# First-layer messages moved into the sort block, on TensorE and ScalarE through one PSUM bank

A Trainium2 kernel in raw Bass, reviewed for correctness before it was run.

## The reference

~~~python
import numpy as np
import jax
import jax.numpy as jnp
def _softmax(x, axis=-1):
    return jax.nn.softmax(x, axis=axis)
def _gelu(x):
    return jax.nn.gelu(x, approximate=True)
def _silu(x):
    return jax.nn.silu(x)
def _sigmoid(x):
    return jax.nn.sigmoid(x)
def _layernorm(x, axis=-1, eps=1e-05):
    m = jnp.mean(x, axis=axis, keepdims=True)
    v = jnp.var(x, axis=axis, keepdims=True)
    return (x - m) / jnp.sqrt(v + eps)
def _scatter_add(tgt, idx, src, axis=0):
    return tgt.at[idx].add(src)
def _segment_sum(src, seg, n):
    return jax.ops.segment_sum(src, seg, n)
kernel_name = 'mk_gnn_resnorm_d2_gnn_r8_d932fc'
def setup_inputs(seed: int=0):
    np.random.seed(seed)
    _w = jnp.asarray
    def _rec_inputs():
        import jax
        import jax.numpy as jnp
        _gk = jax.random.key(seed)
        x = -0.0003713 + 1 * jax.random.normal(jax.random.fold_in(_gk, 1), (12500, 128), jnp.float32)
        _s = jax.random.randint(jax.random.fold_in(_gk, 2), (100000,), 0, 12500, jnp.int32)
        _d = jax.random.randint(jax.random.fold_in(_gk, 3), (100000,), 0, 12500, jnp.int32)
        _loop = jnp.arange(12500, dtype=jnp.int32)
        src = jnp.concatenate([_s, _d, _loop])
        dst = jnp.concatenate([_d, _s, _loop])
        _o = jnp.argsort(dst, stable=True)
        src = src[_o]
        dst = dst[_o]
        edge_type_9 = jax.random.randint(jax.random.fold_in(_gk, 12), (212500,), 0, 9, jnp.int32)
        return (x, src, dst, edge_type_9)
    x, src, dst, edge_type_9 = _rec_inputs()
    def _L0_gnn_setup():
        import jax, jax.numpy as jnp
        import numpy as np
        N_NODES = 12500
        N_EDGES = 75000
        H = 128
        NUM_STEPS = 5
        key = jax.random.key(seed)
        ks = jax.random.split(key, 8)
        s = 0.05
        return {'x': jax.random.normal(ks[0], (N_NODES, H), dtype=jnp.float32), 'edge_index': jax.random.randint(ks[1], (2, N_EDGES), 0, N_NODES, dtype=jnp.int64), 'W_msg': jax.random.normal(ks[2], (H, H), dtype=jnp.float32) * s, 'b_msg': jax.random.normal(ks[3], (H,), dtype=jnp.float32) * s, 'W_ih': jax.random.normal(ks[4], (3 * H, H), dtype=jnp.float32) * s, 'W_hh': jax.random.normal(ks[5], (3 * H, H), dtype=jnp.float32) * s, 'b_ih': jax.random.normal(ks[6], (3 * H,), dtype=jnp.float32) * s, 'b_hh': jax.random.normal(ks[7], (3 * H,), dtype=jnp.float32) * s}
    _L0_gnn_all = _L0_gnn_setup()
    _L0_gnn_in = {k: v for k, v in _L0_gnn_all.items() if k in ('W_msg', 'b_msg', 'W_ih', 'W_hh', 'b_ih', 'b_hh')}
    del _L0_gnn_all
    def _L1_gnn_setup():
        import jax, jax.numpy as jnp
        import numpy as np
        NUM_EDGE_TYPES = 8
        HIDDEN = 128
        N_NODES = 6250
        N_EDGES = 75000
        def _gru_cell(x, h, W_ih, W_hh, b_ih, b_hh):
            H = h.shape[-1]
            gi = x @ W_ih.T + b_ih
            gh = h @ W_hh.T + b_hh
            i_r, i_z, i_n = (gi[:, :H], gi[:, H:2 * H], gi[:, 2 * H:])
            h_r, h_z, h_n = (gh[:, :H], gh[:, H:2 * H], gh[:, 2 * H:])
            r = jax.nn.sigmoid(i_r + h_r)
            z = jax.nn.sigmoid(i_z + h_z)
            n = jnp.tanh(i_n + r * h_n)
            return (1.0 - z) * n + z * h
        key = jax.random.key(seed)
        ks = jax.random.split(key, 10)
        H = HIDDEN
        h = jax.random.normal(ks[0], (N_NODES, H), dtype=jnp.float32)
        edge_index = jax.random.randint(ks[1], (2, N_EDGES), 0, N_NODES, dtype=jnp.int32)
        edge_type = jax.random.randint(ks[2], (N_EDGES,), 0, NUM_EDGE_TYPES + 1, dtype=jnp.int32)
        s = 1.0 / np.sqrt(H)
        W_msg = jax.random.uniform(ks[3], (H, H), jnp.float32, -s, s)
        b_msg = jax.random.uniform(ks[4], (H,), jnp.float32, -s, s)
        edge_embed = jax.random.normal(ks[5], (NUM_EDGE_TYPES + 1, H), dtype=jnp.float32)
        W_ih = jax.random.uniform(ks[6], (3 * H, H), jnp.float32, -s, s)
        W_hh = jax.random.uniform(ks[7], (3 * H, H), jnp.float32, -s, s)
        b_ih = jax.random.uniform(ks[8], (3 * H,), jnp.float32, -s, s)
        b_hh = jax.random.uniform(ks[9], (3 * H,), jnp.float32, -s, s)
        return {'h': h, 'edge_index': edge_index, 'edge_type': edge_type, 'num_nodes': N_NODES, 'W_msg': W_msg, 'b_msg': b_msg, 'edge_embed': edge_embed, 'W_ih': W_ih, 'W_hh': W_hh, 'b_ih': b_ih, 'b_hh': b_hh}
    _L1_gnn_all = _L1_gnn_setup()
    _L1_gnn_in = {k: v for k, v in _L1_gnn_all.items() if k in ('W_msg', 'b_msg', 'edge_embed', 'W_ih', 'W_hh', 'b_ih', 'b_hh')}
    del _L1_gnn_all
    return {'x': x, 'src': src, 'dst': dst, 'edge_type_9': edge_type_9, 'L0_gnn_W_msg': _L0_gnn_in['W_msg'], 'L0_gnn_b_msg': _L0_gnn_in['b_msg'], 'L0_gnn_W_ih': _L0_gnn_in['W_ih'], 'L0_gnn_W_hh': _L0_gnn_in['W_hh'], 'L0_gnn_b_ih': _L0_gnn_in['b_ih'], 'L0_gnn_b_hh': _L0_gnn_in['b_hh'], 'L1_gnn_W_msg': _L1_gnn_in['W_msg'], 'L1_gnn_b_msg': _L1_gnn_in['b_msg'], 'L1_gnn_edge_embed': _L1_gnn_in['edge_embed'], 'L1_gnn_W_ih': _L1_gnn_in['W_ih'], 'L1_gnn_W_hh': _L1_gnn_in['W_hh'], 'L1_gnn_b_ih': _L1_gnn_in['b_ih'], 'L1_gnn_b_hh': _L1_gnn_in['b_hh']}
def reference(x, src, dst, edge_type_9, L0_gnn_W_msg, L0_gnn_b_msg, L0_gnn_W_ih, L0_gnn_W_hh, L0_gnn_b_ih, L0_gnn_b_hh, L1_gnn_W_msg, L1_gnn_b_msg, L1_gnn_edge_embed, L1_gnn_W_ih, L1_gnn_W_hh, L1_gnn_b_ih, L1_gnn_b_hh):
    import jax
    import jax.numpy as jnp
    def _L0_gnn_ref(x, edge_index, W_msg, b_msg, W_ih, W_hh, b_ih, b_hh):
        import jax, jax.numpy as jnp
        import numpy as np
        N_NODES = 12500
        N_EDGES = 75000
        H = 128
        NUM_STEPS = 5
        num_nodes = x.shape[0]
        row, col = (edge_index[0], edge_index[1])
        def step(h, _):
            messages = h[col] @ W_msg.T + b_msg
            agg = jax.ops.segment_sum(messages, row, num_segments=num_nodes)
            gi = agg @ W_ih.T + b_ih
            gh = h @ W_hh.T + b_hh
            i_r, i_z, i_n = jnp.split(gi, 3, axis=-1)
            h_r, h_z, h_n = jnp.split(gh, 3, axis=-1)
            r = jax.nn.sigmoid(i_r + h_r)
            z = jax.nn.sigmoid(i_z + h_z)
            n = jnp.tanh(i_n + r * h_n)
            h_new = (1.0 - z) * n + z * h
            return (h_new, None)
        h, _ = jax.lax.scan(step, x, None, length=NUM_STEPS)
        return h
    def _L1_gnn_ref(h, edge_index, edge_type, num_nodes, W_msg, b_msg, edge_embed, W_ih, W_hh, b_ih, b_hh):
        import jax, jax.numpy as jnp
        import numpy as np
        NUM_EDGE_TYPES = 8
        HIDDEN = 128
        N_NODES = 6250
        N_EDGES = 75000
        def _gru_cell(x, h, W_ih, W_hh, b_ih, b_hh):
            H = h.shape[-1]
            gi = x @ W_ih.T + b_ih
            gh = h @ W_hh.T + b_hh
            i_r, i_z, i_n = (gi[:, :H], gi[:, H:2 * H], gi[:, 2 * H:])
            h_r, h_z, h_n = (gh[:, :H], gh[:, H:2 * H], gh[:, 2 * H:])
            r = jax.nn.sigmoid(i_r + h_r)
            z = jax.nn.sigmoid(i_z + h_z)
            n = jnp.tanh(i_n + r * h_n)
            return (1.0 - z) * n + z * h
        src = edge_index[0]
        dst = edge_index[1]
        src_h = h[src] @ W_msg.T + b_msg
        emb = edge_embed[jnp.clip(edge_type, 0, NUM_EDGE_TYPES)]
        msg = src_h + emb
        messages = jax.ops.segment_sum(msg, dst, num_segments=num_nodes)
        h_new = _gru_cell(messages, h[:num_nodes], W_ih, W_hh, b_ih, b_hh)
        result = jnp.zeros_like(h).at[:num_nodes].set(h_new)
        return result
    edge_index = jnp.stack([src, dst])
    x = _layernorm(x + _L0_gnn_ref(x, edge_index, L0_gnn_W_msg, L0_gnn_b_msg, L0_gnn_W_ih, L0_gnn_W_hh, L0_gnn_b_ih, L0_gnn_b_hh), axis=-1)
    x = _layernorm(x + _L1_gnn_ref(x, edge_index, edge_type_9, 12500, L1_gnn_W_msg, L1_gnn_b_msg, L1_gnn_edge_embed, L1_gnn_W_ih, L1_gnn_W_hh, L1_gnn_b_ih, L1_gnn_b_hh), axis=-1)
    return x
_drawn_inputs = setup_inputs
def setup_inputs(seed=0):
    import zlib
    import numpy as np
    out = dict(_drawn_inputs(seed))
    spreads = {}
    factors = {'L1_gnn_b_ih': 7.033, 'L1_gnn_b_hh': 8.0}
    for name, (base, spread) in spreads.items():
        noise = np.random.default_rng([zlib.crc32(name.encode()), seed]).standard_normal(out[name].shape)
        drawn = base * np.exp(spread * noise) if base else spread * noise
        out[name] = jnp.asarray(drawn.astype(out[name].dtype))
    for name, factor in factors.items():
        out[name] = (out[name] * factor).astype(out[name].dtype)
    return out
~~~

## The kernel before

This version passed the check below.

Parts that the change does not touch are left out, as marked.

~~~python
from contextlib import ExitStack
import concourse.bass as bass
from concourse import mybir
ALU = mybir.AluOpType
ACT = mybir.ActivationFunctionType
AX = mybir.AxisListType
F32 = mybir.dt.float32
F16 = mybir.dt.float16
F8 = mybir.dt.float8e4
I32 = mybir.dt.int32
U32 = mybir.dt.uint32
NODES = 12500
EDGES = 212500
H = 128
TYPES = 9
TC = 12
NT = 125
NTILES = NODES // NT
WT = 4
WN = NT * WT
WINDOWS = NODES // WN
EC = 125
CHUNKS = EDGES // EC
STEPS = 5
EPS = 1e-5
FAR = 1 << 20
def general_path(nc, x, src, dst, etype, W0, W1, b0, b1, bm0, bm1, emb, out):
    with ExitStack() as ctx:
        def sb(name, shape, dt=F32):
            return ctx.enter_context(nc.sbuf_tensor(name, shape, dt))
        def psum(name, shape, dt=F32):
            return ctx.enter_context(nc.psum_tensor(name, shape, dt))
        def sem(name):
            return ctx.enter_context(nc.semaphore(name))
        rows = nc.dram_tensor("state", [NODES, H], F32, kind="Internal").ap()
        sums = nc.dram_tensor("edge_sums", [NODES, H + TC], F32, kind="Internal").ap()
# ... lines 37 to 143 left out
        def sum_edges(layer, in_sb, out_sb):
            with nc.Block() as block:
# ... lines 146 to 154 left out
                def _(pool):
                    take(pool, sums_clear)
                    with pool.Fori(0, CHUNKS):
# ... lines 158 to 163 left out
                        pool.indirect_dma_start(sums, bass.IndirectOffsetOnAxis(ap=write_row[:, :], axis=0),
                                                acc[:, :], None, bounds_check=NODES - 1, oob_is_err=False).then_inc(scattered, 16)
                        pool.wait_ge(scattered, 16)
                        pool.inc_swdge_sem([msg_in, acc_in, scattered], [16, 16, 16], mode="sub")
                        pool.sem_inc(idx_used, 1)
                @block.vector
                def _(dve):
                    dve.sem_inc(idx_used, 1)
                    with dve.Fori(0, CHUNKS) as c:
                        take(dve, idx_used)
                        dve.tensor_copy(out_f[:, :], out_sb[:, bass.ds(c, 1)]).then_inc(idx_pe, 1)
                        dve.tensor_copy(in_row[:, :], in_sb[:, bass.ds(c, 1)]).then_inc(idx_pool, 1)
                        dve.tensor_copy(out_row[:, :], out_sb[:, bass.ds(c, 1)]).then_inc(idx_pool, 1)
                        if layer:
                            dve.tensor_scalar(msg[:, H:H + TC], iota_t[:, :], typ_f[:, bass.ds(c, 1)], None, ALU.is_equal).then_inc(dve_own, 1)
                        else:
                            dve.tensor_scalar(msg[:, H:H + TC], iota_t[:, :], 0.0, None, ALU.is_equal).then_inc(dve_own, 1)
                        take(dve, bcast)
                        dve.tensor_scalar(same[:, :], banks[0][0:EC, 0:EC], out_f[:, :], None, ALU.is_equal).then_inc(dve_own, 1)
                        dve.wait_ge(dve_own, 2)
                        dve.tensor_tensor(scrap[:, :], same[:, :], lower[:, :], ALU.mult).then_inc(dve_own, 1)
                        dve.wait_ge(dve_own, 3)
                        dve.tensor_reduce(dups[:, :], scrap[:, :], mybir.AxisListType.X, ALU.max).then_inc(dve_own, 1)
                        dve.wait_ge(dve_own, 4)
                        dve.scalar_tensor_tensor(out=write_f[:, :], in0=dups[:, :], scalar=float(FAR), in1=out_f[:, :],
                                                 op0=ALU.mult, op1=ALU.add).then_inc(dve_own, 1)
                        take(dve, dve_own, 5)
                        dve.tensor_copy(write_row[:, :], write_f[:, :]).then_inc(acc_done, 1)
# ... lines 192 to 198 left out
                def _(pe):
                    with pe.Fori(0, CHUNKS):
                        take(pe, idx_pe)
                        pe.transpose(banks[0][0:EC, 0:EC], out_f[:, 0:1].to_broadcast([EC, EC]), ident[0:EC, 0:EC]).then_inc(bcast, 1)
                        take(pe, same_ready)
                        pe.matmul(banks[1][0:EC, 0:H + TC], same[:, :], msg[:, :], start=True, stop=True).then_inc(sel_done, 1)
        (win_in, h_in, res_in, turned, s_done, agg_ps, agg_sb, gates_ps, rz_done, pre_n, n_done, new_done, back_ps,
         var_done, std_done, rows_done, stored) = (sem(n) for n in
# ... lines 207 to 210 left out
        def gru(L, residual, result):
            with nc.Block() as block:
                @block.sync
                def _(sp):
                    with sp.Fori(0, WINDOWS) as w:
                        sp.dma_start(s_rows[:, :, :], windows(sums)[w]).then_inc(win_in, 16)
                        sp.dma_start(h_rows[:, :, :], windows(rows)[w]).then_inc(h_in, 16)
                        if residual is not None:
                            sp.dma_start(res[:, :, :], windows(residual)[w]).then_inc(res_in, 16)
# ... lines 220 to 223 left out
                def _(pe):
                    with pe.Fori(0, WINDOWS):
# ... lines 226 to 234 left out
                        pe.matmul(banks[2][:, 0:WN], w_sb[:, L, 0:H], sT[:, :], start=True, stop=False)
                        pe.matmul(banks[2][:, 0:WN], emb_sb[:, L, :], cT[:, :], start=False, stop=True).then_inc(agg_ps, 1)
                        take(pe, agg_sb)
                        for g in range(2):
                            pe.matmul(banks[3 + g][:, 0:WN], w_ih(L, g), agg[:, :], start=True, stop=False)
                            pe.matmul(banks[3 + g][:, 0:WN], w_hh(L, g), hT[:, :], start=False, stop=True)
                        pe.matmul(banks[5][:, 0:WN], w_ih(L, 2), agg[:, :], start=True, stop=True)
                        pe.matmul(banks[6][:, 0:WN], w_hh(L, 2), hT[:, :], start=True, stop=True).then_inc(gates_ps, 1)
                        take(pe, new_done)
                        for t in range(WT):
# ... lines 245 to 258 left out
                def _(dve):
                    with dve.Fori(0, WINDOWS):
# ... lines 261 to 267 left out
                        dve.scalar_tensor_tensor(out=t_g[:, :], in0=banks[6][:, 0:WN], scalar=b_sb[:, L, 6:7], in1=r_g[:, :],
                                                 op0=ALU.add, op1=ALU.mult).then_inc(dve_own, 1)
                        take(dve, dve_own)
                        dve.tensor_tensor(t_g[:, :], t_g[:, :], banks[5][:, 0:WN], ALU.add).then_inc(pre_n, 1)
                        take(dve, n_done)
                        dve.tensor_tensor(d_g[:, :], hT[:, :], n_g[:, :], ALU.subtract).then_inc(dve_own, 1)
                        take(dve, dve_own)
                        dve.tensor_tensor(d_g[:, :], d_g[:, :], z_g[:, :], ALU.mult).then_inc(dve_own, 1)
                        take(dve, dve_own)
                        dve.tensor_tensor(new_T[:, :], d_g[:, :], n_g[:, :], ALU.add).then_inc(new_done, 1)
# ... lines 278 to 307 left out
        gru(1, rows, out)
P = 128
COLS = 2048
KEYS = P * COLS
ROWS = KEYS // P
RUN = 16
BLOCKS = WINDOWS * NTILES
HALF = BLOCKS // 2
CODE_SHIFT, FROM_SHIFT, TO_SHIFT = 20, 13, 4
PAD_CODE = 2008
JOB_COLS = -(-BLOCKS // P)
EXTRA = JOB_COLS
JC = JOB_COLS + 1
WJ = NTILES + WT
TILE = 512
class Fast:
    pass
def take(eng, sem, n=1):
    eng.wait_ge(sem, n)
    eng.sem_inc(sem, -n)
def find_jobs(nc, f, src, dst, etype):
    with ExitStack() as ctx:
        def sb(name, shape, dt=F32):
            return ctx.enter_context(nc.sbuf_tensor(name, shape, dt))
        def sem(name):
            return ctx.enter_context(nc.semaphore(name))
        banks = [ctx.enter_context(nc.psum_tensor(f"sort_bank{i}", [P, 512], F32)) for i in range(8)]
        bufs = [sb("keys_a", [P, COLS]), sb("keys_b", [P, COLS])]
        making = ExitStack()
        def made(name, dt=F32):
            return making.enter_context(nc.sbuf_tensor(name, [EC, CHUNKS], dt))
        lane = sb("lane", [P, 1], I32)
        bits = sb("bits", [P, 8], I32)
        sign = sb("sign", [P, 9])
        flip = sb("flip", [P, 8])
        raw = [made(n, I32) for n in ("raw_from", "raw_to", "raw_kind")]
        fl = [made(f"fl{i}") for i in range(8)]
        integer, low = made("integer", I32), made("low", I32)
        keys_d = nc.dram_tensor("sorted_keys", [ROWS + 1, P], F32, kind="Internal").ap()
        firsts_d = nc.dram_tensor("first_keys", [ROWS], F32, kind="Internal").ap()
        edges_in, own, sign_ready = sem("edges_in"), sem("own"), sem("sign_ready")
        to_pe, on_psum, off_psum = sem("to_pe"), sem("on_psum"), sem("off_psum")
        own_n = 0
        key_u = bufs[0][:, :].bitcast(U32)
        with nc.Block() as block:
            @block.sync
            def _(sp):
                for t, d in zip(raw, (dst, src, etype)):
                    sp.dma_start(t[:, :], d).then_inc(edges_in, 16)
                sp.wait_ge(edges_in, 48)
            @block.gpsimd
            def _(pool):
                pool.iota(lane[:, :], [[1, 1]], base=0, channel_multiplier=1).then_inc(sign_ready, 1)
                pool.memset(bufs[0][:, :].bitcast(I32), PAD_CODE << CODE_SHIFT).then_inc(sign_ready, 1)
                pool.wait_ge(sign_ready, 2)
                pool.memset(f.msgs0[96:P, :, :, :], 0.0)
            @block.vector
            def _(dve):
# ... lines 366 to 389 left out
                step(dve.tensor_copy(low[:, :], kind))
                step(dve.scalar_tensor_tensor(out=tile, in0=window, scalar=-float(WT), in1=tile, op0=ALU.mult, op1=ALU.add))
                step(dve.tensor_scalar(tmp, tile, 0.0, float(NTILES), ALU.is_lt, ALU.mult))
                step(dve.tensor_tensor(tile, tile, tmp, ALU.add))
                step(dve.scalar_tensor_tensor(out=tile, in0=window, scalar=float(NTILES), in1=tile, op0=ALU.mult, op1=ALU.add))
                block_code(dve, step, tile, window, tmp, frm)
                step(dve.tensor_copy(integer[:, :], frm))
                dve.wait_ge(sign_ready, 2)
                step(dve.tensor_scalar(integer[:, :], integer[:, :], CODE_SHIFT, None, ALU.logical_shift_left))
                step(dve.tensor_tensor(bufs[0][0:EC, 0:CHUNKS].bitcast(I32), integer[:, :], low[:, :], ALU.bitwise_or))
                step(dve.memset(sign[:, :], 1.0))
                for b in range(7):
                    step(dve.tensor_scalar(bits[:, b:b + 1], lane[:, :], b, 1, ALU.logical_shift_right, ALU.bitwise_and))
                    step(dve.tensor_scalar(sign[:, b + 1:b + 2], bits[:, b:b + 1], -2.0, 1.0, ALU.mult, ALU.add))
                step(dve.tensor_tensor(flip[:, :], sign[:, 1:9], sign[:, 0:8], ALU.mult))
                dve.sem_inc(own, -n)
        making.close()
        NAT = COLS.bit_length() - 1
        ALL = KEYS.bit_length() - 1
        BANK = 512
        sorted_in = []
        def pairs(buf, j, cols=slice(0, COLS)):
            return buf[:, cols].rearrange("p (a t d) -> p a t d", t=2, d=1 << j)
        with nc.Block() as block:
            @block.vector
            def _(dve):
                n, evicted, cur = 0, 0, 0
                def step(*instructions):
                    nonlocal n
                    n += 1
                    instructions[-1].then_inc(own, 1)
# ... lines 421 to 461 left out
                        step(dve.tensor_tensor(o[:, :, 0, :], v[:, :, 0, :], v[:, :, 1, :], ALU.min),
                             dve.tensor_tensor(o[:, :, 1, :], v[:, :, 0, :], v[:, :, 1, :], ALU.max))
                        cur = 1 - cur
                sorted_in.append(cur)
            def sources():
                cur = (NAT - 1) * NAT // 2 % 2
                for k in range(NAT, ALL + 1):
                    cur = 1 - cur
                    if k > NAT:
                        yield cur
                        cur = 1 - cur
                        cur = (cur + k - NAT) % 2
                        yield cur
                        cur = 1 - cur
                    cur = (cur + NAT) % 2
            @block.tensor
            def _(pe):
                for turn, cur in enumerate(sources()):
                    for b in range(4):
                        pe.wait_ge(to_pe, turn * 4 + b + 1)
                        for i in range(4 * b, 4 * b + 4):
                            ins = pe.transpose(banks[b][:, (i % 4) * P:(i % 4 + 1) * P], bufs[cur][:, i * P:(i + 1) * P], f.ident[:, :])
                        ins.then_inc(on_psum, 1)
            @block.scalar
            def _(act):
                for turn, cur in enumerate(sources()):
                    for b in range(4):
                        act.wait_ge(on_psum, turn * 4 + b + 1)
                        act.copy(bufs[1 - cur][:, b * BANK:(b + 1) * BANK], banks[b][:, :]).then_inc(off_psum, 1)
        f.keys, f.spare = bufs[sorted_in[0]], bufs[1 - sorted_in[0]]
        f.keys_d, f.firsts_d = keys_d, firsts_d
        cut_jobs(nc, f, sem, sb, banks)
def block_code(dve, step, number, neg, tmp, out):
    step(dve.tensor_scalar(neg, number, float(HALF), None, ALU.is_lt))
    step(dve.tensor_scalar(tmp, number, -1.0, float(HALF - 1), ALU.mult, ALU.add))
    step(dve.tensor_scalar(number, number, -float(HALF), None, ALU.add))
    step(dve.tensor_tensor(out, number, tmp, ALU.max))
    step(dve.scalar_tensor_tensor(out=out, in0=neg, scalar=2048.0, in1=out, op0=ALU.mult, op1=ALU.add))
    step(dve.tensor_scalar(out, out, 8.0, None, ALU.add))
def cut_jobs(nc, f, sem, sb, banks):
    firsts = sb("firsts", [P, ROWS])
# ... lines 503 to 525 left out
    with nc.Block() as block:
# ... lines 527 to 538 left out
        def _(pool):
# ... lines 540 to 545 left out
            def gather(out, index, sem_in):
                pool.indirect_dma_start(out, None, f.keys_d, bass.IndirectOffsetOnAxis(ap=index, axis=0)).then_inc(sem_in, 16)
            for c in range(JC):
                gather(row_a[:, c, :], rows_i[:, 0, c:c + 1], rows_in)
# ... lines 550 to 624 left out
        def _(pe):
            m = 0
            for i in range(3):
                pe.wait_ge(fields, i + 1)
                for c0 in range(0, JC, 4):
# ... lines 630 to 634 left out
                    m += 1
            pe.matmul(banks[7][0:1, 0:2], f.ones[:, 0:1], sums[:, :], start=True, stop=True).then_inc(total, 1)
        @block.scalar
        def _(act):
# ... lines 639 to 643 left out
                    act.activation(out[:, c0 * P:c0 * P + width], banks[m % 7][:, 0:width], ACT.Copy,
                                   bias=-1.0 if i == 0 else 0.0).then_inc(moved, 1)
                    m += 1
                    if m % -(-JC // 4) == 0:
                        act.wait_ge(moved, m)
                        act.sem_inc(field_used, 1)
GROUP = WT
GROUPS = NTILES // GROUP
LOAD = 10
LOADS = NTILES // LOAD
SLOTS = 5
BATCH = 8
WORDS = TILE // 4
def windows_of(a):
    return a.rearrange("(w t p) f -> w p t f", t=WT, p=NT)
LOW = 2048.0
def network(nc, f, x, xT, out):
    with ExitStack() as ctx:
        def sb(name, shape, dt=F32):
            return ctx.enter_context(nc.sbuf_tensor(name, shape, dt))
        def sem(name):
            return ctx.enter_context(nc.semaphore("net_" + name))
        banks = [ctx.enter_context(nc.psum_tensor(f"net_bank{i}", [P, TILE], F32)) for i in range(4)]
        pair = [ctx.enter_context(nc.psum_tensor(f"net_pair{i}", [P, 2, TILE], F32)) for i in range(2)]
        halves = [[p[:, i, :] for i in range(2)] for p in pair]
        sums_ps, gates_ps = (banks[0:2], halves[0]), banks[2:4] + halves[1]
        msg_ps, turn_ps = gates_ps[0], gates_ps[1]
        msgs = [f.msgs0, sb("messages1", [P, NTILES, 2, H], F16)]
        h, agg, high = sb("h_win", [H, WN]), sb("agg_win", [H, WN]), sb("high_win", [H, WN])
        r_g, z_g, n_g, t_g, d_g, new = (sb(n + "_win", [H, WN]) for n in ("r", "z", "n", "t", "d", "new"))
        msg, rest = sb("msg_win", [NT, WT, H]), sb("rest_win", [NT, WT, H])
# ... lines 675 to 685 left out
        state_d = nc.dram_tensor("state_T", [H, NODES], F32, kind="Internal").ap()
        rows_d = nc.dram_tensor("normed_rows", [NODES, H], F32, kind="Internal").ap()
        def window(a, w):
            return a[:, bass.ds(w * WN, WN)]
        def pe_messages(pe, Lm, of):
            for t in range(WT):
                ins = pe.matmul(msg_ps[0:NT, t * H:(t + 1) * H], of[:, t * NT:(t + 1) * NT], f.w[:, Lm, 0:H], start=True, stop=True)
            ins.then_inc(msg_done, 1)
        def by_tile(ps):
            return ps[0:NT, :].rearrange("p (t f) -> p t f", t=WT)
        def dve_messages(dve, Lm, to, w):
            take(dve, msg_done)
            dve.drain()
            dve.tensor_tensor(msg[:, :, :], by_tile(msg_ps), f.b_msg[0:NT, Lm, :].unsqueeze(1).to_broadcast([NT, WT, H]), ALU.add).then_inc(msg_ready, 1)
            take(dve, high_ready)
            dve.tensor_tensor(rest[:, :, :], msg[:, :, :], to[0:NT, bass.ds(w * WT, WT), 0, :], ALU.subtract).then_inc(rest_ready, 1)
        def act_messages(act, to, w, then=None):
            take(act, msg_ready)
            act.copy(to[0:NT, bass.ds(w * WT, WT), 0, :], msg[:, :, :]).then_inc(high_ready, 1)
            if then:
                then()
# ... lines 707 to 726 left out
        def dve_candidate(dve, L, ps_i, ps_h):
            dve.scalar_tensor_tensor(out=d_g[:, :], in0=ps_h[:, 0:WN], scalar=f.b[:, L, 6:7], in1=r_g[:, :],
                                     op0=ALU.add, op1=ALU.mult).then_inc(own, 1)
            take(dve, own)
            dve.tensor_tensor(t_g[:, :], d_g[:, :], ps_i[:, 0:WN], ALU.add).then_inc(pre_n, 1)
        def dve_new(dve):
            take(dve, n_ready)
            dve.tensor_tensor(d_g[:, :], h[:, :], n_g[:, :], ALU.subtract).then_inc(own, 1)
            take(dve, own)
            dve.tensor_tensor(t_g[:, :], d_g[:, :], z_g[:, :], ALU.mult).then_inc(own, 1)
            take(dve, own)
            dve.tensor_tensor(new[:, :], t_g[:, :], n_g[:, :], ALU.add).then_inc(new_ready, 1)
# ... lines 739 to 747 left out
        def dve_moments(dve, bank):
            take(dve, back_done)
            take(dve, res_in, 16)
            dve.tensor_tensor(msg[:, :, :], res[:, :, :], by_tile(bank), ALU.add).then_inc(own, 1)
            take(dve, own)
            for t in range(WT):
# ... lines 754 to 763 left out
            dve.reciprocal(rstd[:, :], std[:, :]).then_inc(own, 1)
            take(dve, own)
            for t in range(WT):
                last = dve.tensor_scalar(rows[:, t, :], msg[:, t, :], mv[:, t, 0:1], rstd[:, t:t + 1], ALU.subtract, ALU.mult)
            last.then_inc(rows_ready, 1)
        def act_norm(act):
            take(act, var_ready)
            act.activation(std[:, :], var[:, :], ACT.Sqrt).then_inc(std_ready, 1)
        def act_sums(act, parity):
            take(act, sums_done)
            act.copy(high[:, :], sums_ps[parity][0][:, 0:WN]).then_inc(high_out, 1)
        def dve_sums(dve, parity):
            take(dve, high_out)
            dve.scalar_tensor_tensor(out=agg[:, :], in0=sums_ps[parity][1][:, 0:WN], scalar=1.0 / LOW, in1=high[:, :],
                                     op0=ALU.mult, op1=ALU.add).then_inc(agg_ready, 1)
        def first_messages():
            with nc.Block() as block:
                @block.sync
                def _(sp):
                    sp.dma_start(state_d, xT).then_inc(state_out, 16)
                    with sp.Fori(0, WINDOWS) as w:
                        take(sp, state_free)
                        sp.dma_start(h[:, :], window(xT, w)).then_inc(h_in, 16)
                @block.tensor
                def _(pe):
                    with pe.Fori(0, WINDOWS):
                        take(pe, h_in, 16)
                        pe_messages(pe, 0, h)
                @block.vector
                def _(dve):
                    dve.sem_inc(state_free, 1)
                    with dve.Fori(0, WINDOWS) as w:
                        dve_messages(dve, 0, msgs[0], w)
                        dve.sem_inc(state_free, 1)
                @block.scalar
                def _(act):
                    with act.Fori(0, WINDOWS) as w:
                        act_messages(act, msgs[0], w)
            with nc.Block() as block:
                @block.sync
                def _(sp):
                    take(sp, state_free)
                    take(sp, state_out, 16)
        state_free = sem("state_free")
        def advance(now, after_it, norm):
            Lm = 1 if norm else 0
            with nc.Block() as block:
                @block.sync
                def _(sp):
                    with sp.Fori(0, WINDOWS) as w:
                        for g in range(LOADS):
                            take(sp, load_free[g % SLOTS])
                            sp.dma_start(loads[g % SLOTS][:, :], f.tiles_d[w][:, g * LOAD * WORDS:(g + 1) * LOAD * WORDS]).then_inc(load_in[g % SLOTS], 16)
                    for free in load_free:
                        take(sp, free)
                @block.tensor
                def _(pe):
                    def sums(parity, post):
                        for g in range(LOADS):
# ... lines 823 to 859 left out
                def _(act):
                    def load_state(w):
                        act.dma_start(h[:, :], window(state_d, w)).then_inc(h_in, 16)
                        if norm:
                            act.dma_start(res[:, :, :], windows_of(x)[w]).then_inc(res_in, 16)
                    def post(w, last=False):
                        def move():
                            act.dma_start(window(state_d, w), new[:, :]).then_inc(state_out, 16)
                            if norm:
                                act.dma_start(windows_of(rows_d)[w], rows[:, :, :]).then_inc(rows_out, 16)
# ... lines 870 to 904 left out
        def build_and_advance():
            with ExitStack() as building:
                def sb(name, shape, dt=F32):
                    return building.enter_context(nc.sbuf_tensor(name, shape, dt))
# ... lines 909 to 927 left out
                BEHIND = 2
                PE_RZ, PE_N, PE_MSG = 1, 5, 12
                ACT_RZ, ACT_N, ACT_MSG = 2, 7, 13
                DVE_RZ, DVE_N, DVE_NEW, DVE_MSG = 4, 7, 9, 15
                with nc.Block() as block:
# ... lines 933 to 982 left out
                    def _(pe):
                        def tiles(g):
                            for n, (slot, c) in enumerate(jobs):
# ... lines 986 to 996 left out
                                pe.matmul(out[:, WN:TILE], lhs, hot_kind[ring[b]][:, i, :], start=start, stop=stop,
                                          skip_group_check=True).then_inc(hot_free, 1)
                                ins = pe.matmul(out[:, 0:WN], lhs, hot_to[n % BATCH][:, :], start=False, stop=stop, skip_group_check=True)
                                if stop and slot % 2 == 1:
# ... lines 1001 to 1024 left out
                                tiles(g)
                                if post:
                                    after(g)
                                if g >= BEHIND:
                                    sums(g - BEHIND)
                            for g in range(GROUPS - BEHIND, GROUPS):
                                sums(g)
                        window_sums(False)
                        with pe.Fori(1, WINDOWS):
                            window_sums(True)
                        for g in range(GROUPS):
                            after(g)
                    @block.scalar
                    def _(act):
                        def load_state(w):
                            act.dma_start(h[:, :], window(state_d, w)).then_inc(h_in, 16)
                        def after(g, w, last=False):
                            def move():
                                act.dma_start(window(state_d, w), new[:, :]).then_inc(state_out, 16)
                                if not last:
                                    load_state(w + 1)
                            if g == ACT_RZ:
                                take(act, rz_done)
                                act.activation(r_g[:, :], gates_ps[0][:, 0:WN], ACT.Sigmoid, bias=f.b[:, 0, 1:2])
                                act.activation(z_g[:, :], gates_ps[1][:, 0:WN], ACT.Sigmoid, bias=f.b[:, 0, 2:3]).then_inc(rz_ready, 1)
                            if g == ACT_N:
                                take(act, pre_n)
                                act.activation(n_g[:, :], t_g[:, :], ACT.Tanh, bias=f.b[:, 0, 3:4]).then_inc(n_ready, 1)
                            if g == ACT_MSG:
                                act_messages(act, msgs[1], w, move)
                        def window_strips(w):
                            for g in range(GROUPS):
                                take(act, strip_free)
                                for half in range(2):
                                    take(act, pair_ready)
                                    words = strip[g % SLOTS][:, 2 * half * WORDS:2 * (half + 1) * WORDS]
                                    act.activation(words.bitcast(F8), pair[half][:, :, :].rearrange("p a b -> p (a b)"), ACT.Copy,
                                                   saturate=False).then_inc(strip_ready if half else pair_free[0], 1)
                                if w is not None:
                                    after(g, w)
# ... lines 1065 to 1075 left out
                    def _(sp):
                        sp.sem_inc(pair_free[1], 1)
                        with sp.Fori(0, WINDOWS) as w:
# ... lines 1079 to 1082 left out
                            for g in range(GROUPS):
                                at = (w + g) % GROUPS * (GROUP * WORDS)
                                sp.dma_start(group_msgs[g % SLOTS][:, :, :, :], msgs[0][:, bass.ds((w + g) % GROUPS * GROUP, GROUP), :, :]).then_inc(group_in[g % SLOTS], 16)
                                take(sp, strip_ready)
                                sp.sem_inc(pair_free[1], 1)
                                sp.sem_inc(strip_seen, 1)
                                sp.dma_start(f.tiles_d[w][:, bass.ds(at, GROUP * WORDS)], strip[g % SLOTS][:, :]).then_inc(strip_out[g % SLOTS], 16)
                                if g >= SLOTS - 2:
                                    sent(g - SLOTS + 2)
                            for g in range(GROUPS - SLOTS + 2, GROUPS):
                                sent(g)
                with nc.Block() as block:
                    @block.tensor
                    def _(pe):
                        take(pe, pair_free[0])
                        take(pe, pair_free[1])
        first_messages()
        build_and_advance()
        with ExitStack() as ring:
            loads = [ring.enter_context(nc.sbuf_tensor(f"load{i}", [P, LOAD * WORDS], U32)) for i in range(SLOTS)]
            advance(1, 0, False)
            with nc.Fori(0, STEPS // 2 - 1):
                advance(0, 1, False)
                advance(1, 0, False)
            advance(0, 1, True)
        PART = WINDOWS // SLOTS
        KINDS_TURN, EMBED, GATES, BACK, STORE = 6, 12, 18, 50, 84
        strips = [msgs[0][:, :, :, :].rearrange("p k t f -> p (k t f)").bitcast(U32)[:, i * PART * GROUP * WORDS:(i + 1) * PART * GROUP * WORDS]
                  .rearrange("p (w g c) -> p w g c", w=PART, g=GROUP) for i in range(SLOTS)]
        turned = [sb(f"turned{i}", [NT, WN], F16) for i in range(4)]
        ident16 = sb("ident16", [NT, NT], F16)
        kinds = sb("kinds", [NT, WINDOWS, GROUP, TC])
# ... lines 1115 to 1121 left out
        L = 1
        with nc.Block() as block:
            @block.sync
            def _(sp):
                by_node = f.tiles_d.rearrange("w p c -> p w c")
                with sp.Fori(0, WINDOWS) as v:
                    for i in range(SLOTS):
                        take(sp, load_free[i])
                        sp.dma_start(strips[i].rearrange("p w g c -> p w (g c)"),
                                     by_node[:, i * PART:(i + 1) * PART, bass.ds(v * GROUP * WORDS, GROUP * WORDS)]).then_inc(load_in[i], 16)
                for free in load_free:
                    take(sp, free)
            @block.tensor
            def _(pe):
# ... lines 1136 to 1149 left out
                def after(k):
# ... lines 1151 to 1155 left out
                    if k == EMBED:
                        take(pe, kindT_ready)
                        pe.matmul(gates_ps[1][:, 0:WN], f.emb[:, :], kindT[:, :], start=True, stop=True).then_inc(embed_done, 1)
                    if k == GATES:
                        take(pe, agg_full)
# ... lines 1161 to 1184 left out
            def _(act):
                def load_state(v):
                    act.dma_start(h[:, :], window(state_d, v)).then_inc(h_in, 16)
                    act.dma_start(res[:, :, :], windows_of(rows_d)[v]).then_inc(res_in, 16)
                def after(k, v, last=False):
                    if k == GATES + 4:
                        take(act, gates_done)
# ... lines 1192 to 1203 left out
                def tiles(v=None):
                    for k in range(0, NTILES, 2):
                        take(act, tile_done[0])
                        act.copy(turned[k % 4][:, :], turn[0][0:NT, 0:WN]).then_inc(tile_out[0], 1)
                        if v is not None:
                            after(k, v)
# ... lines 1210 to 1217 left out
            def _(dve):
# ... lines 1219 to 1237 left out
                def tiles(post):
# ... lines 1239 to 1253 left out
                    dve.scalar_tensor_tensor(out=agg_msgs[:, :], in0=low_ps[:, 0:WN], scalar=1.0 / LOW, in1=high[:, :],
                                             op0=ALU.mult, op1=ALU.add).then_inc(agg_ready, 1)
                dve.tensor_copy(ident16[:, :], f.ident[0:NT, 0:NT]).then_inc(ident_ready, 1)
                for free in load_free:
                    dve.sem_inc(free, 1)
# ... lines 1259 to 1265 left out
def gnn_kernel(nc, x, xT, src, dst, etype, W0, W1, b0, b1, bm0, bm1, emb, out):
    with ExitStack() as ctx:
        f = Fast()
        def sb(name, shape, dt=F32):
            return ctx.enter_context(nc.sbuf_tensor(name, shape, dt))
        def sem(name):
            return ctx.enter_context(nc.semaphore(name))
        f.ident, f.zeros, f.ones = sb("f_ident", [P, P]), sb("f_zeros", [1, P]), sb("f_ones", [P, 1])
        f.general = sb("general", [1, 1], I32)
        f.tiles_d = nc.dram_tensor("adjacency", [WINDOWS, P, NTILES * WORDS], U32, kind="Internal").ap()
# ... lines 1276 to 1281 left out
        with nc.Block() as block:
            @block.sync
            def _(sp):
                for i, (W, b, bm) in enumerate(((W0, b0, bm0), (W1, b1, bm1))):
                    sp.dma_start(f.w[:, i, :], W).then_inc(weights_in, 16)
                    sp.dma_start(f.b[:, i, :], b).then_inc(weights_in, 16)
                    sp.dma_start(f.b_msg[:, i, :], bm.to_broadcast([P, H])).then_inc(weights_in, 16)
                sp.wait_ge(zeroed, 1)
                sp.dma_start(f.emb[0:TYPES, :], emb).then_inc(weights_in, 16)
                sp.wait_ge(weights_in, 112)
            @block.gpsimd
            def _(pool):
                pool.memset(f.emb[:, :], 0.0).then_inc(zeroed, 1)
                pool.iota(diff[:, :], [[1, P]], base=0, channel_multiplier=-1).then_inc(diff_ready, 1)
            @block.vector
            def _(dve):
                dve.memset(f.zeros[:, :], 0.0)
                dve.memset(f.ones[:, :], 1.0)
                dve.wait_ge(diff_ready, 1)
                dve.tensor_scalar(f.ident[:, :], diff[:, :], 0.0, None, ALU.is_equal).then_inc(made, 1)
                dve.wait_ge(weights_in, 112)
                dve.tensor_tensor(f.b[:, :, 1:3], f.b[:, :, 1:3], f.b[:, :, 4:6], ALU.add).then_inc(made, 1)
                dve.wait_ge(made, 2)
        f.msgs0 = sb("messages0", [P, NTILES, 2, H], F16)
        f.job_from, f.job_to, f.job_kind = (sb(n, [P, JC * P], F16) for n in ("job_from", "job_to", "job_kind"))
        find_jobs(nc, f, src, dst, etype)
        general = nc.values_load(f.general[0:1, 0:1])
        with nc.If(general != 0):
            general_path(nc, x, src, dst, etype, W0, W1, b0, b1, bm0, bm1, emb, out)
        with nc.Else():
            network(nc, f, x, xT, out)
def kernel(x, src, dst, edge_type_9, L0_gnn_W_msg, L0_gnn_b_msg, L0_gnn_W_ih, L0_gnn_W_hh, L0_gnn_b_ih, L0_gnn_b_hh,
           L1_gnn_W_msg, L1_gnn_b_msg, L1_gnn_edge_embed, L1_gnn_W_ih, L1_gnn_W_hh, L1_gnn_b_ih, L1_gnn_b_hh):
    import numpy as np
    import concourse.bacc as bacc
    from concourse import mybir
    from concourse.bass_utils import run_bass_kernel_spmd
    def weights(msg, ih, hh):
        return np.concatenate([np.asarray(a).T for a in (msg, ih, hh)], axis=1)
    def biases(msg, ih, hh):
        return np.concatenate([np.asarray(a).reshape(-1, H) for a in (msg, ih, hh)]).T
# ... lines 1323 to 1338 left out
    args = [nc.dram_tensor(k, a.shape, mybir.dt.from_np(a.dtype), kind="ExternalInput").ap() for k, a in arrays.items()]
    out = nc.dram_tensor("out_0", (NODES, H), mybir.dt.float32, kind="ExternalOutput").ap()
# ... lines 1341 to 1344 left out
~~~

## The change

The sort in `find_jobs` is led by VectorE, so the first messages `x @ W + b` are now made beside it by SP, TensorE and ScalarE, and the separate `first_messages` pass disappears. Each window of 500 nodes fills one spare PSUM bank. ScalarE rounds it to fp16 as the high half, TensorE subtracts that half in place with a negated identity, and ScalarE stores the remainder times `LOW` as the low half. The first build step then loads its state straight from `xT`, so the copy of `xT` into `state_d` is no longer needed.

~~~diff
--- before.py
+++ after.py
@@ -319,14 +319,15 @@
 EXTRA = JOB_COLS
 JC = JOB_COLS + 1
 WJ = NTILES + WT
 TILE = 512
+LOW = 2048.0
 class Fast:
     pass
 def take(eng, sem, n=1):
     eng.wait_ge(sem, n)
     eng.sem_inc(sem, -n)
-def find_jobs(nc, f, src, dst, etype):
+def find_jobs(nc, f, src, dst, etype, xT):
     with ExitStack() as ctx:
         def sb(name, shape, dt=F32):
             return ctx.enter_context(nc.sbuf_tensor(name, shape, dt))
         def sem(name):
@@ -339,16 +340,19 @@
         lane = sb("lane", [P, 1], I32)
         bits = sb("bits", [P, 8], I32)
         sign = sb("sign", [P, 9])
         flip = sb("flip", [P, 8])
+        x_win, ones_row, minus = sb("x_win", [H, WN]), sb("ones_row", [1, NT]), sb("minus_ident", [NT, NT], F16)
+        msg_bank = banks[7]
         raw = [made(n, I32) for n in ("raw_from", "raw_to", "raw_kind")]
         fl = [made(f"fl{i}") for i in range(8)]
         integer, low = made("integer", I32), made("low", I32)
         keys_d = nc.dram_tensor("sorted_keys", [ROWS + 1, P], F32, kind="Internal").ap()
         firsts_d = nc.dram_tensor("first_keys", [ROWS], F32, kind="Internal").ap()
         edges_in, own, sign_ready = sem("edges_in"), sem("own"), sem("sign_ready")
         to_pe, on_psum, off_psum = sem("to_pe"), sem("on_psum"), sem("off_psum")
-        own_n = 0
+        x_in, x_used, first_made, first_high, first_rest, bank_free = (
+            sem(n) for n in ("x_in", "x_used", "first_made", "first_high", "first_rest", "bank_free"))
         key_u = bufs[0][:, :].bitcast(U32)
         with nc.Block() as block:
             @block.sync
             def _(sp):
@@ -401,8 +405,10 @@
                 for b in range(7):
                     step(dve.tensor_scalar(bits[:, b:b + 1], lane[:, :], b, 1, ALU.logical_shift_right, ALU.bitwise_and))
                     step(dve.tensor_scalar(sign[:, b + 1:b + 2], bits[:, b:b + 1], -2.0, 1.0, ALU.mult, ALU.add))
                 step(dve.tensor_tensor(flip[:, :], sign[:, 1:9], sign[:, 0:8], ALU.mult))
+                step(dve.memset(ones_row[:, :], 1.0))
+                step(dve.tensor_scalar(minus[:, :], f.ident[0:NT, 0:NT], -1.0, None, ALU.mult))
                 dve.sem_inc(own, -n)
         making.close()
         NAT = COLS.bit_length() - 1
         ALL = KEYS.bit_length() - 1
@@ -473,18 +479,47 @@
                         cur = (cur + k - NAT) % 2
                         yield cur
                         cur = 1 - cur
                     cur = (cur + NAT) % 2
+            def of_window(half, w):
+                return f.msgs0[0:NT, bass.ds(w * WT, WT), half, :]
+            @block.sync
+            def _(sp):
+                sp.sem_inc(x_used, 1)
+                with sp.Fori(0, WINDOWS) as w:
+                    take(sp, x_used)
+                    sp.dma_start(x_win[:, :], xT[:, bass.ds(w * WN, WN)]).then_inc(x_in, 16)
+                take(sp, x_used)
             @block.tensor
             def _(pe):
+                with pe.Fori(0, WINDOWS) as w:
+                    take(pe, x_in, 16)
+                    take(pe, bank_free)
+                    for t in range(WT):
+                        out = msg_bank[0:NT, t * H:(t + 1) * H]
+                        pe.matmul(out, x_win[:, t * NT:(t + 1) * NT], f.w[:, 0, 0:H], start=True, stop=False, skip_group_check=True)
+                        ins = pe.matmul(out, ones_row[:, :], f.b_msg[0:1, 0, :], start=False, stop=True, skip_group_check=True)
+                    ins.then_inc(first_made, 1)
+                    take(pe, first_high)
+                    pe.sem_inc(x_used, 1)
+                    pe.matmul(msg_bank[0:NT, :], minus[:, :], of_window(0, w), start=False, stop=True,
+                              skip_group_check=True).then_inc(first_rest, 1)
+                take(pe, bank_free)
                 for turn, cur in enumerate(sources()):
                     for b in range(4):
                         pe.wait_ge(to_pe, turn * 4 + b + 1)
                         for i in range(4 * b, 4 * b + 4):
                             ins = pe.transpose(banks[b][:, (i % 4) * P:(i % 4 + 1) * P], bufs[cur][:, i * P:(i + 1) * P], f.ident[:, :])
                         ins.then_inc(on_psum, 1)
             @block.scalar
             def _(act):
+                act.sem_inc(bank_free, 1)
+                by_tile = msg_bank[0:NT, :].rearrange("p (t f) -> p t f", t=WT)
+                with act.Fori(0, WINDOWS) as w:
+                    take(act, first_made)
+                    act.copy(of_window(0, w), by_tile).then_inc(first_high, 1)
+                    take(act, first_rest)
+                    act.activation(of_window(1, w), by_tile, ACT.Copy, scale=LOW).then_inc(bank_free, 1)
                 for turn, cur in enumerate(sources()):
                     for b in range(4):
                         act.wait_ge(on_psum, turn * 4 + b + 1)
                         act.copy(bufs[1 - cur][:, b * BANK:(b + 1) * BANK], banks[b][:, :]).then_inc(off_psum, 1)
@@ -655,9 +690,8 @@
 BATCH = 8
 WORDS = TILE // 4
 def windows_of(a):
     return a.rearrange("(w t p) f -> w p t f", t=WT, p=NT)
-LOW = 2048.0
 def network(nc, f, x, xT, out):
     with ExitStack() as ctx:
         def sb(name, shape, dt=F32):
             return ctx.enter_context(nc.sbuf_tensor(name, shape, dt))
@@ -775,37 +809,8 @@
         def dve_sums(dve, parity):
             take(dve, high_out)
             dve.scalar_tensor_tensor(out=agg[:, :], in0=sums_ps[parity][1][:, 0:WN], scalar=1.0 / LOW, in1=high[:, :],
                                      op0=ALU.mult, op1=ALU.add).then_inc(agg_ready, 1)
-        def first_messages():
-            with nc.Block() as block:
-                @block.sync
-                def _(sp):
-                    sp.dma_start(state_d, xT).then_inc(state_out, 16)
-                    with sp.Fori(0, WINDOWS) as w:
-                        take(sp, state_free)
-                        sp.dma_start(h[:, :], window(xT, w)).then_inc(h_in, 16)
-                @block.tensor
-                def _(pe):
-                    with pe.Fori(0, WINDOWS):
-                        take(pe, h_in, 16)
-                        pe_messages(pe, 0, h)
-                @block.vector
-                def _(dve):
-                    dve.sem_inc(state_free, 1)
-                    with dve.Fori(0, WINDOWS) as w:
-                        dve_messages(dve, 0, msgs[0], w)
-                        dve.sem_inc(state_free, 1)
-                @block.scalar
-                def _(act):
-                    with act.Fori(0, WINDOWS) as w:
-                        act_messages(act, msgs[0], w)
-            with nc.Block() as block:
-                @block.sync
-                def _(sp):
-                    take(sp, state_free)
-                    take(sp, state_out, 16)
-        state_free = sem("state_free")
         def advance(now, after_it, norm):
             Lm = 1 if norm else 0
             with nc.Block() as block:
                 @block.sync
@@ -1036,9 +1041,9 @@
                             after(g)
                     @block.scalar
                     def _(act):
                         def load_state(w):
-                            act.dma_start(h[:, :], window(state_d, w)).then_inc(h_in, 16)
+                            act.dma_start(h[:, :], window(xT, w)).then_inc(h_in, 16)
                         def after(g, w, last=False):
                             def move():
                                 act.dma_start(window(state_d, w), new[:, :]).then_inc(state_out, 16)
                                 if not last:
@@ -1095,9 +1100,8 @@
                     @block.tensor
                     def _(pe):
                         take(pe, pair_free[0])
                         take(pe, pair_free[1])
-        first_messages()
         build_and_advance()
         with ExitStack() as ring:
             loads = [ring.enter_context(nc.sbuf_tensor(f"load{i}", [P, LOAD * WORDS], U32)) for i in range(SLOTS)]
             advance(1, 0, False)
@@ -1303,9 +1307,9 @@
                 dve.tensor_tensor(f.b[:, :, 1:3], f.b[:, :, 1:3], f.b[:, :, 4:6], ALU.add).then_inc(made, 1)
                 dve.wait_ge(made, 2)
         f.msgs0 = sb("messages0", [P, NTILES, 2, H], F16)
         f.job_from, f.job_to, f.job_kind = (sb(n, [P, JC * P], F16) for n in ("job_from", "job_to", "job_kind"))
-        find_jobs(nc, f, src, dst, etype)
+        find_jobs(nc, f, src, dst, etype, xT)
         general = nc.values_load(f.general[0:1, 0:1])
         with nc.If(general != 0):
             general_path(nc, x, src, dst, etype, W0, W1, b0, b1, bm0, bm1, emb, out)
         with nc.Else():
~~~

## The check

The check is the build for the chip, then a run in the instruction-level simulator with its race detector on. The run must end, and the outputs must be finite and agree with the reference within bounds. The ways it can end:

A. it passes
B. a data race: two accesses to the same memory (SBUF, PSUM or DRAM) that nothing orders, a PSUM bank conflict among them
C. a semaphore race: a wait that different increments can meet, or an increment or clear that is not ordered with a wait and can change what the wait sees
D. deadlock or hang: instructions wait on each other for ever, whether the build finds the cycle, the simulator stops, or the run times out
E. NaN or inf turns up in an output or on the way
F. wrong values: finite, but they differ from the reference by more than the check allows
G. a read of memory that was never written or still holds another tile's data, or an access out of bounds
H. the build refuses the kernel: no space, an operand or instruction that the hardware rules do not allow, or a check of the builder such as low-precision accumulation
I. the chip stops the program with an error

## The review, before the run

**Least trusted: accumulation in `msg_bank`.** Four tiles share `banks[7]`, at columns 0–127, 128–255, 256–383 and 384–511, all on partitions 0–124. For each `t` the code issues a `start=True` matmul of `x_win`, then a `start=False` matmul of `ones_row` for the bias. After all four it issues one `start=False` matmul of `minus` over all 512 columns.

The Trainium skill's PSUM page says that a starting matmul clears the written-bits of the whole 2 KiB bank on the quadrants it touches, and leaves the data alone. The trace for one window is:
- t=0: bits of 0–127 set; the bias adds correctly.
- t=1: `start=True` clears the whole bank, 0–127 included, then sets 128–255.
- t=2 and t=3 do the same. At the end only 384–511 have their bits set.

The data of all four tiles is intact, so `act.copy(of_window(0, w), by_tile)` stores the right high half. The `minus` matmul then adds in columns 384–511, giving `msg - high`. In columns 0–383 the bits are clear, so it overwrites and leaves `-high`.

ScalarE stores `LOW * (-high)` as the low half there. `dve_sums` rebuilds `high + low / 2048`, so three of every four source tiles contribute exactly zero to the first aggregation. Message entries have a standard deviation near 0.57, so the stored value is in the low thousands. That is finite in fp16, hence no inf.

The simulator follows this bank-wide rule. The passing `build_and_advance` starts only the `out[:, WN:TILE]` matmul and gives `out[:, 0:WN]` `start=False`, which works only if the start clears the whole bank. `skip_group_check=True` silences the group check on the new group.

The old code was safe with four starts per bank because nothing accumulated afterwards, and VectorE computed the remainder.

Size of the error: an aggregate over about 17 messages loses three quarters of its terms in step one of five. The gates and state move by tenths, and the remaining steps do not shrink that to rounding level.

**Semaphores, 25 trips.**
- `x_used`: 1 + 25 increments, 25 + 1 takes. The next DMA into `x_win` follows `take(pe, first_high)`, which implies that the matmuls reading it have completed.
- `bank_free`: 1 + 25 increments, 25 + 1 takes.
- `x_in`, `first_made`, `first_high`, `first_rest`: one producer and one take per trip. Each next increment comes after the previous take through the handshake chain.

There is no cycle. The sort on VectorE merely waits for `off_psum` until the loops end.

**PSUM ordering.** TensorE writes and ScalarE reads of bank 7 alternate under `first_made`, `first_high`, `first_rest` and `bank_free`. The sort's visible TensorE and ScalarE code uses banks 0–3 only. `cut_jobs` uses bank 7 in a later block.

**`msgs0`.** The Pool memset of partitions 96–127 is in the previous block, and the block end should order it. TensorE reads the high half after `first_high`. Partitions 125–127 stay zero.

**Shapes.** The bias matmul has K=1, M=125, N=128. `minus` is 125×125 fp16 against 512 moving columns, exactly one bank. The moving operand is 3-D against a 2-D output; the counts agree.

**Space.** `x_win`, `ones_row` and `minus` add about 2.75 KB per partition to roughly 181 KB at the peak. They are allocated before `making`, so closing it still frees the top.

**State source.** `load_state` in the build reads `xT`. `state_d` is written for every window there before `advance` reads it. The removed `own_n` and `state_free` have no other visible use.

Chances: A 6%, B 4%, C 2%, D 2%, E 2%, F 79%, G 1%, H 4%, I 0%.

Forecast: F

## The result

The version gave wrong values.

~~~text
output 0 (12500, 128): relative error 2.346e-01 (under 2e-2 is asked for); farthest at (3045, 96): -1.6803704500198364 for -3.517794370651245
~~~

## The repair

A later version passed the same check. Against the failing version:

~~~diff
--- before.py
+++ after.py
@@ -490,19 +490,19 @@
                     sp.dma_start(x_win[:, :], xT[:, bass.ds(w * WN, WN)]).then_inc(x_in, 16)
                 take(sp, x_used)
             @block.tensor
             def _(pe):
                 with pe.Fori(0, WINDOWS) as w:
                     take(pe, x_in, 16)
                     take(pe, bank_free)
                     for t in range(WT):
                         out = msg_bank[0:NT, t * H:(t + 1) * H]
-                        pe.matmul(out, x_win[:, t * NT:(t + 1) * NT], f.w[:, 0, 0:H], start=True, stop=False, skip_group_check=True)
+                        pe.matmul(out, x_win[:, t * NT:(t + 1) * NT], f.w[:, 0, 0:H], start=t == 0, stop=False, skip_group_check=True)
                         ins = pe.matmul(out, ones_row[:, :], f.b_msg[0:1, 0, :], start=False, stop=True, skip_group_check=True)
                     ins.then_inc(first_made, 1)
                     take(pe, first_high)
                     pe.sem_inc(x_used, 1)
                     pe.matmul(msg_bank[0:NT, :], minus[:, :], of_window(0, w), start=False, stop=True,
                               skip_group_check=True).then_inc(first_rest, 1)
                 take(pe, bank_free)
                 for turn, cur in enumerate(sources()):
                     for b in range(4):
~~~

## Why

The fault is the flag in `pe.matmul(out, x_win[:, t * NT:(t + 1) * NT], f.w[:, 0, 0:H], start=True, stop=False, skip_group_check=True)`. The line runs four times per window, for `t` = 0 to 3. All four outputs lie in the same bank, `banks[7]`, on partitions 0–124, so they touch the same four quadrants.

By the Trainium skill's PSUM page, a starting matmul clears the written-bits of the whole 2 KiB bank on the quadrants it writes, and leaves the data alone. A later matmul without start adds where the bit is set and overwrites where it is clear.

For one window the order is as follows.

- `t` = 0 clears the bank's bits and sets columns 0–127. The bias matmul on `ones_row` adds there.
- `t` = 1, 2 and 3 each clear the whole bank again, then set only their own 128 columns. Each bias matmul follows its own start directly, so all four tiles hold the right `x @ W + b`.
- After `t` = 3, only columns 384–511 have their bits set.
- `act.copy(of_window(0, w), by_tile)` stores a correct high half for all four tiles.
- The `minus` matmul covers all 512 columns with `start=False`. In 384–511 it adds and gives `msg - high`. In 0–383 it overwrites and leaves `-high`.
- `act.activation(of_window(1, w), by_tile, ACT.Copy, scale=LOW)` stores `2048 * (-high)` as the low half for those three tiles.

`dve_sums` then forms `high + low / 2048`. An edge whose sending node (`dst` in this layer, where the reference gathers `h[col]`) has `(node // 125) % 4` equal to 0, 1 or 2 contributes `high - high`, in effect nothing. That is 9375 of the 12500 nodes. A node has 212500 / 12500 = 17 incoming edges on average, so the first of the five steps aggregates about a quarter of its terms. Everything stays finite, so no NaN appears, and the check reports a relative error of 2.346e-01 where 2e-2 is allowed.

The repair changes one expression, `start=True` to `start=t == 0`. Now the first tile clears the bank once per window. That also removes the bits left from the previous window. Tiles 1 to 3 find their bits clear, overwrite and set them, and their bias matmuls add. When `minus` arrives, all 512 columns have their bits set, so it subtracts everywhere.

This is a cure: the arithmetic becomes the intended one, and `skip_group_check=True` is unchanged. No other line differs, so the semaphores, the loads from `xT` and the moved `LOW` had no part in the failure, and they pass in the repaired version.

The two runs together also show that a start in the simulator clears bits outside its own columns. If it cleared only its own columns, the failing version would have been right.

No run above dumps `f.msgs0` or the bank. The figure 2.346e-01 and the worst element (3045, 96) are therefore not derived here. The affected tiles are tiles of sending nodes, so the row of the worst element does not point at one.

## On a chip

The chip would give wrong numbers too, with no error raised: the skill's PSUM page measures on trn2 that a second start in the same bank and quadrants makes the earlier group's next matmul overwrite its partial sum. No chip run of this kernel is shown.

## The review in hindsight

The review was right. It separated data from written-bits: it followed the bits of all 512 columns through the four starts, found only 384–511 set at the end, and then asked what a full-width `start=False` matmul does in the other 384. It also saw why the same four starts were harmless in the old `pe_messages`: nothing accumulated afterwards, and VectorE made the remainder.

One support was firmer than the print allows. It said the passing `build_and_advance` "works only if the start clears the whole bank", yet lines 986–996 and 1001–1024, beside the matmuls it relied on, are left out and could hold another start. The pair of failing and repaired runs shows that a start clears bits past its own columns; that passage alone did not.

## What to carry to other kernels

When a change adds a later accumulating matmul to a PSUM bank that several matmuls fill by column slices, list the written-bits of every slice after each start. A start clears the whole bank on its quadrants, so where something must still accumulate onto earlier slices there, the matmul of a later slice on those quadrants may not carry it. Slices that keep the right data can still have lost their bits, and the fault stays hidden until something accumulates onto them. Where `skip_group_check=True` is set, do this count by hand.
